# A change to a kernel

A Trainium2 kernel in raw Bass. Each change is traced through the code before it is run; then its result is given, and at the end why.

## The inputs

From the reference program:

~~~python
kernel_name = 'mk_early_fusion_d1_tok_img512_r4_073b1d'
~~~

The reference program's inputs, by name, type and shape:

~~~text
x: float32 [16, 3, 176, 208]
txt: float32 [16, 128, 128]
L0_tok_W: float32 [128, 768]
L0_tok_b: float32 [128]
L0_tok_cls_token: float32 [1, 1, 128]
L0_tok_pos_emb: float32 [1, 144, 1]
L0_attn_in_w: float32 [512, 128]
L0_attn_in_b: float32 [512]
L0_attn_conv_w: float32 [256, 1, 4]
L0_attn_conv_b: float32 [256]
L0_attn_xp_w: float32 [288, 256]
L0_attn_xp_b: float32 [288]
L0_attn_dt_w: float32 [256, 256]
L0_attn_dt_b: float32 [256]
L0_attn_A_log: float32 [256, 16]
L0_attn_D_skip: float32 [256]
L0_attn_out_w: float32 [128, 256]
L0_attn_out_b: float32 [128]
L0_attn_ln_g: float32 [128]
L0_attn_ln_b: float32 [128]
L0_ffn_Wr: float32 [128, 8]
L0_ffn_W1: float32 [8, 128, 512]
L0_ffn_b1: float32 [8, 512]
L0_ffn_W2: float32 [8, 512, 128]
L0_ffn_b2: float32 [8, 128]
~~~

## The kernel

This version passes the check below. Parts that the changes do not touch are left out, as marked.

~~~python
from contextlib import ExitStack
import concourse.bass as bass
from concourse import mybir
ALU = mybir.AluOpType
ACT = mybir.ActivationFunctionType
AX = mybir.AxisListType
F32 = mybir.dt.float32
BF16 = mybir.dt.bfloat16
I32 = mybir.dt.int32
P = 128
B = 16
NPATCH = 143
TI = NPATCH + 1
T = TI + 128
KT = 6
NH = 2
NS = 16
KC = 4
E = 8
FT = 4
# ... lines 21 to 24 left out
NG = B * T // UNIT
TILES = E * CAP // P
AHEAD = 3
ROW = P + E
SETS = 6
# ... lines 30 to 35 stand in the diff
NSTEP = NBITS // 2
S_GONE = -104.0
HEAD = 17
REST = T - HEAD
SEG = REST + 1
# ... lines 41 to 43 left out
V_INB, V_CB, V_DTIN, V_DTB, V_D, V_OUTB, V_LNG, V_LNB, V_EPS, V_LE, V_B1 = 0, 4, 6, 8, 10, 12, 13, 14, 15, 16, 17
NV = V_B1 + E * FT
def each_batch(eng, body):
    body(0, 0, True)
    body(1, 1, True)
    with eng.Fori(1, B // 2) as i:
        for s in range(2):
            body(i * 2 + s, s, False)
def pipelined(eng, *steps):
    lag = max(g for _, g in steps)
    start = lag + 2 + lag % 2
    def turn(i):
        for body, g in steps:
            if 0 <= i - g < B:
                body(i - g, (i - g) % 2)
    for i in range(start):
        turn(i)
    with eng.Fori(start // 2, B // 2) as k:
        for p in range(2):
            for body, g in steps:
                body(k * 2 + (p - g), (p - g) % 2)
    for i in range(B, B + lag):
        turn(i)
def freed(eng, sem, b, back, per=1):
    if not isinstance(b, int):
        eng.wait_ge(sem, b * per + (1 - back) * per)
    elif b >= back:
        eng.wait_ge(sem, min(b + 1 - back, B) * per)
def nothing(*_):
    pass
def build_program(nc, patches, txt, tokw, tok_rows, tok_cols, vecs, inw, convw, xpw, xprow, xpb, dtw, alog, outw, wr,
# ... lines 75 to 79 left out
    dt_tab = [nc.dram_tensor(f"dt_tab{g}", [P * NH, 2, QUAD, REST], F32, kind="Internal").ap()
              for g in range(B // QUAD)]
    carry_tab = nc.dram_tensor("carry_tab", [P * PAIRS, CARRY], F32, kind="Internal").ap()
    with ExitStack() as ctx:
        def sb(name, shape, dt=F32):
            return ctx.enter_context(nc.sbuf_tensor(name, shape, dt))
        def sem(name):
            return ctx.enter_context(nc.semaphore(name))
        psum = ctx.enter_context(nc.psum_tensor("psum", [P, 8 * 512], F32))
        bank = [psum[:, i * 512:(i + 1) * 512] for i in range(8)]
        WORK = 15232
        first = sb("first", [P, 2 * KT * TI + KT * P + 2 * NH * T])
        work = sb("work", [P, WORK])
        xn = sb("xn", [P, B, T])
        xs = sb("xs", [P, B, NH, T])
        dt = sb("dt", [P, B, NH, T])
        dtx = sb("dtx", [P, B, NH, T])
        vec = sb("vec", [P, NV])
        nvec = sb("nvec", [P, 2 * NH])
        ident = sb("ident", [P, P])
        tri = sb("tri", [P, P])
        meanm = sb("meanm", [P, P])
# ... lines 102 to 107 stand in the diff
        xprow_s = sb("xprow_s", [P, NH, NH * P])
        wdt = sb("wdt", [P, NH, NH * P])
        dt_bias = sb("dt_bias", [P, NH])
        dtw_s = sb("dtw_s", [P, NH, NH * P])
        outw_s = sb("outw_s", [P, NH, P])
        convw_s = sb("convw_s", [P, NH * KC])
        negA = sb("negA", [P, NH, NS])
        wr_s = sb("wr_s", [P, E])
        group = sb("group", [P, P])
        below = sb("below", [P, P])
        steps = sb("steps", [P, NSTEP, WAYS - 1], I32)
        lowx = sb("lowx", [P, P], BF16)
        def view(arr, off, *shape, rows=P, dtype=F32):
# ... lines 121 to 123 left out
            v = arr[0:rows, off:off + (size if dtype != BF16 else size // 2)]
            if dtype != F32:
                v = v.bitcast(dtype)
# ... lines 127 to 131 left out
        class Scratch:
            def __init__(self, off=B * T):
                self.off = off
            def take(self, *shape, **kw):
                size = 1
                for d in shape:
                    size *= d
                v = view(work, self.off, *shape, **kw)
                self.off += size if kw.get("dtype") != BF16 else size // 2
                assert self.off <= WORK, self.off
                return v
            def two(self, *shape, **kw):
                return [self.take(*shape, **kw) for _ in range(2)]
        def row(arr, b):
            return arr[:, bass.ds(b, 1), :].rearrange("p o t -> p (o t)")
        def both(arr, b):
            return arr[:, bass.ds(b, 1), :, :].rearrange("p o h t -> p (o h) t")
        stage_done = [sem(f"stage{k}_done") for k in range(3)]
# ... lines 150 to 152 left out
        passed = sem("passed")
        def apart(eng):
            eng.sem_inc(passed, 1)
        block = ctx.enter_context(nc.Block())
        class Norm:
            def __init__(self, name, src, dst, src_ok, m):
                self.src, self.dst, self.src_ok, self.turn = src, dst, src_ok, (self, 1)
                self.mean, self.cent, self.sq, self.var, self.log, self.rstd, self.out = (
                    sem(f"{name}_{n}") for n in ("mean", "cent", "sq", "var", "log", "rstd", "out"))
# ... lines 162 to 172 left out
            def act_square(self, b, s):
# ... lines 174 to 176 left out
                act.activation(self.sqb[s], row(self.dst, b), ACT.Square).then_inc(self.sq, 1)
            def act_rstd(self, b, s):
                act = nc.scalar
                act.wait_ge(self.var, b + 1)
                act.activation(self.logb[s], bank[6][:, 0:T], ACT.Ln, bias=vec[:, V_EPS:V_EPS + 1]).then_inc(
# ... lines 182 to 184 left out
                act.activation(self.rsb[s], self.logb[s], ACT.Exp, scale=-0.5).then_inc(self.rstd, 1)
            def dve_center(self, b, s):
# ... lines 187 to 190 left out
            def dve_scale(self, b, s):
# ... lines 192 to 194 left out
        (consts_in, late_in, tok_mm, tok_ev, in_mm, in_ev, conv_tap, conv_ok, c_exp, c_log, c_sig, x_ok, pads_ok,
         nvec_ok, negA_exp, negA_ok, h_saved) = (
            sem(n) for n in ("consts_in", "late_in", "tok_mm", "tok_ev", "in_mm", "in_ev", "conv_tap", "conv_ok",
                             "c_exp", "c_log", "c_sig", "x_ok", "pads_ok", "nvec_ok", "negA_exp", "negA_ok",
                             "h_saved"))
        batch_in = [sem(f"batch_in{s}") for s in range(2)]
# ... lines 201 to 203 left out
        dlog = [view(first, 2 * KT * TI + KT * P + i * NH * T, NH, T) for i in range(2)]
        tokr_s = m.take(P, rows=3)
        tokc_s = m.take(TI, rows=3)
        xpad = m.two(NH, T + KC - 1)
        norm_in = Norm("norm_in", hT, xn, tok_ev, m)
        EARLY = [(vec[:, :], vecs), (tokw_s, tokw), (tokr_s, tok_rows), (tokc_s, tok_cols), (meanm[:, :], mean_c),
                 (inw_s[:, :], inw), (convw_s[:, :], convw)]
        LATE = [(ident[:, :], ident_c), (xpw_s[:, :, :], xpw), (xprow_s[:, :, :], xprow), (xpb_s[:, :], xpb),
                (dtw_s[:, :, :], dtw), (negA[:, :, :], alog), (outw_s[:, :, :], outw), (wr_s[:, :], wr),
# ... lines 213 to 225 stand in the diff
                pe.wait_ge(late_in, 16 * len(LATE))
                for a in range(NH):
                    for k in range(NH):
                        mm = nc.tensor.matmul(bank[(4, 7)[a]][:, 0:NH * P], xprow_s[:, k, a * P:(a + 1) * P],
                                              dtw_s[:, k, :], start=(k == 0), stop=(k == NH - 1))
                    mm.then_inc(w_mm, 1)
                for h in range(NH):
                    for k in range(NH):
                        mm = nc.tensor.matmul(bank[1][:, h:h + 1], dtw_s[:, k, h * P:(h + 1) * P],
# ... lines 235 to 241 stand in the diff
                for k in range(NH):
                    mm = nc.tensor.matmul(bank[1][0:32, 0:T], xpw_s[:, k, :], both(xs, b)[:, k, :],
                                          start=(k == 0), stop=(k == NH - 1))
                mm.then_inc(xp_mm, 1)
            def steps(b, s):
                if isinstance(b, int) and b == 0:
                    setup()
                pe.wait_ge(x_ok, b + 1)
                freed(pe, dt_relu, b, 1, NH)
                for h in range(NH):
                    for k in range(NH):
                        mm = nc.tensor.matmul(bank[(4, 7)[h]][:, 0:T], wdt[:, k, h * P:(h + 1) * P],
                                              both(xs, b)[:, k, :], start=(k == 0), stop=(k == NH - 1))
                mm.then_inc(dt_mm, 1)
            return steps, rows
        def steps_act(act):
            def setup(b, s):
                if not (isinstance(b, int) and b == 0):
                    return
                act.wait_ge(late_in, 16 * len(LATE))
                nc.scalar.activation(negA[:, :, :], negA[:, :, :], ACT.Exp).then_inc(negA_exp, 1)
# ... lines 263 to 269 stand in the diff
                apart(act)
                for h in range(NH):
                    a = nc.scalar.activation(both(dt, b)[:, h, :], bank[(4, 7)[h]][:, 0:T], ACT.Abs,
                                             bias=dt_bias[:, h:h + 1])
                a.then_inc(dt_abs, 1)
            def sp_e(b, s):
                act.wait_ge(dt_abs, b + 1)
                apart(act)
                nc.scalar.activation(both(dt, b), both(dt, b), ACT.Exp, scale=-1.0).then_inc(dt_exp, 1)
            def sp_l(b, s):
                act.wait_ge(dt_exp, b + 1)
                freed(act, dt_ok, b, 2)
                apart(act)
                nc.scalar.activation(dlog[s], both(dt, b), ACT.Ln, bias=1.0).then_inc(dt_log, 1)
            def rows(b, s):
                act.wait_ge(xp_mm, b + 1)
                if not (isinstance(b, int) and b < 2):
# ... lines 287 to 298 stand in the diff
                    return
                nc.vector.memset(xhalf[:, :], 1.0).then_inc(xph_ok, 1)
# ... lines 301 to 306 stand in the diff
                nc.vector.tensor_tensor(dt_bias[:, :], bank[1][:, 0:NH], vec[:, V_DTB:V_DTB + NH],
                                        ALU.add).then_inc(bias_ok, 1)
                dve.wait_ge(negA_exp, 1)
                nc.vector.tensor_scalar(negA[:, :, :], negA[:, :, :], -1.0, None, ALU.mult).then_inc(negA_ok, 1)
            def relu(b, s):
                dve.wait_ge(dt_abs, b + 1)
                freed(dve, dt_ok, b, 2)
# ... lines 314 to 334 stand in the diff
                apart(dve)
                nc.vector.tensor_tensor(both(dt, b), dlog[s], drel[s], ALU.add).then_inc(dt_ok, 1)
            def times_x(b, s):
# ... lines 338 to 344 stand in the diff
                if b >= 2:
                    sp.wait_ge(tok_mm, b - 1)
                sp.dma_start(pat[s], patches[b]).then_inc(batch_in[s], 16)
                sp.dma_start(hT[:, b, TI:T], txt[:, b, :]).then_inc(batch_in[s], 16)
            def keep_rows(b):
                s, g, j = b % 2, b // QUAD, b % QUAD
                sp.wait_ge(bcf_ev, b + 1)
                sp.dma_start(bc_head[:, b, :], bcf[s][:, 0:HEAD]).then_inc(bc_kept[s], 16)
                for a in range(2):
                    sp.dma_start(bc_tab[g][:, a, j, :], bcf[s][a * NS:(a + 1) * NS, HEAD:T]).then_inc(bc_kept[s], 16)
            def keep_dt(b):
                g, j = b // QUAD, b % QUAD
                sp.wait_ge(dtx_ok, b + 1)
                for a, arr in enumerate((dt, dtx)):
                    sp.dma_start(dt_tab[g].rearrange("(p h) a j t -> p h a j t", h=NH)[:, :, a, j, :],
                                 arr[:, b, :, HEAD:T]).then_inc(dt_kept, 16)
# ... lines 361 to 370 left out
        def start_pe(pe):
            pe.wait_ge(consts_in, 16 * len(EARLY))
            def tok(b, s):
# ... lines 374 to 376 left out
                for k in range(KT):
                    mm = nc.tensor.matmul(bank[0][:, 0:TI], tokw_s[:, k, :], pat[s][:, k, :], start=False,
                                          stop=(k == KT - 1))
                mm.then_inc(tok_mm, 1)
            def inproj(b, s):
                pe.wait_ge(norm_in.out, b + 1)
                freed(pe, in_ev, b, 1)
                for h in range(NH):
                    mm = nc.tensor.matmul(bank[2 + h][:, 0:T],
                                          inw_s[:, h * P:(h + 1) * P], row(xn, b), start=True, stop=True)
                mm.then_inc(in_mm, 1)
            steps, rows = steps_pe(pe)
            pipelined(pe, (norm_in.pe_mean, 1), (tok, 0), (inproj, 3), (norm_in.pe_var, 1), (steps, 6), (rows, 6))
        def start_act(act):
# ... lines 391 to 395 left out
            def evict(b, s):
                act.wait_ge(tok_mm, b + 1)
                nc.scalar.copy(row(hT, b)[:, 0:TI], bank[0][:, 0:TI]).then_inc(tok_ev, 1)
            def pad(b, s):
                act.wait_ge(in_mm, b + 1)
                freed(act, conv_ok, b, 2)
                for h in range(NH):
# ... lines 403 to 408 stand in the diff
                nc.scalar.activation(both(dtx, b), both(xs, b), ACT.Exp, scale=-1.0).then_inc(c_exp, 1)
            def c_l(b, s):
                act.wait_ge(c_exp, b + 1)
                apart(act)
                nc.scalar.activation(both(dtx, b), both(dtx, b), ACT.Ln, bias=1.0).then_inc(c_log, 1)
            def c_s(b, s):
# ... lines 415 to 424 stand in the diff
            dve.wait_ge(consts_in, 16 * len(EARLY))
            nc.vector.tensor_scalar(nvec[:, :], vec[:, V_INB:V_INB + 2 * NH], -1.0, None, ALU.mult).then_inc(nvec_ok, 1)
# ... lines 427 to 450 stand in the diff
        m = Scratch(0)
        s_rowB, s_rowC = m.two(PAIRS // 2 * B * HEAD)
        s_mask = m.take(QUAD * SEG)
# ... lines 454 to 459 stand in the diff
        at += PAIRS * CARRY
        s_max, s_live, s_ones, s_cnt = (view(first, at + i * PAIRS, PAIRS) for i in range(4))
        at += 4 * PAIRS
        s_tab = view(first, at, PAIRS + 3)
        at += PAIRS + 3
# ... lines 465 to 469 left out
        s_idx = view(first, at + 16, 4, dtype=I32)
        s_jI = view(first, at + 20, 4, dtype=I32)
        at += 24
        live = view(first, at, PAIRS, rows=1, dtype=I32)
# ... lines 474 to 478 left out
        S = {n: sem(f"scan_{n}") for n in ("clip", "src", "out", "logsum", "inp", "state", "decay", "gate", "ltail",
                                           "htail", "wpad", "ysum", "added", "picked")}
        rows_in = [sem(f"scan_rows{i}") for i in range(5)]
        first_in = [sem(f"scan_first{g}") for g in range(B // QUAD)]
        packed = [sem(f"scan_packed{g}") for g in range(B // QUAD)]
        (s_set, s_masked, s_apad, s_flag, s_flagged, s_base, s_list, s_listed, s_tabbed, s_mine_in, s_skip) = (
            sem(n) for n in ("scan_set", "scan_mask", "scan_apad", "scan_flag", "scan_flagged", "scan_base", "scan_list",
# ... lines 486 to 490 left out
        def until(eng, name, value):
            if not isinstance(value, int) or value > 0:
                eng.wait_ge(S[name], value)
        class Head:
            def __init__(self, n):
                self.k = self.n = n
                self.w, self.L = n % 4, n % 2
                self.clips, self.used = 2 * n + 2, n + 1
            def flat(self, buf):
                return buf[:, 0:B * NH * HEAD]
# ... lines 501 to 515 stand in the diff
            def tail(self, a):
                return s_carry[:, self.n, :, a * B:(a + 1) * B].rearrange("p h b -> p b h")
            def last(self, buf):
                return self.flat(buf).rearrange("p (b h t) -> p b h t", h=NH, t=HEAD)[:, :, :, HEAD - 1]
        class Rest:
            def flat(self, buf):
                return buf
            def seg(self, buf):
                return buf.rearrange("p (s t) -> p s t", t=SEG)
            def body(self, buf):
                return self.seg(buf)[:, :, 1:]
            decays = body
            def pads(self, buf):
                return self.seg(buf)[:, :, 0]
        class First(Rest):
# ... lines 531 to 534 left out
                self.clips, self.chunk, self.used = clips + 3, chunk, chunk + 16
            def row(self, rows):
                g, j = self.i // 2, self.i % 2
                at = g // 2 * (NS // 2 * B * HEAD) + (g % 2 * 2 + j) * 2 * REST
                return rows[:, at:at + 2 * REST].rearrange("p (b o t) -> p b o t", b=2, o=1).to_broadcast(
# ... lines 540 to 545 stand in the diff
                return self.by_half(buf)[:, :, h, 1:]
            def tail(self, a):
                return s_carry[:, 0, :, a * B + 2 * self.i:a * B + 2 * self.i + 2].rearrange("p h b -> p b h")
            def pads(self, buf):
                return self.by_half(buf)[:, :, :, 0]
        class Pack(Rest):
# ... lines 552 to 556 left out
            def part(self, arr, a):
                return arr[:, self.region * QUAD:(self.region + 1) * QUAD, :, :].rearrange("p b h t -> p (b h t)")[
                    :, a * QUAD * REST:(a + 1) * QUAD * REST].rearrange("p (b t) -> p b t", b=QUAD)
            def sums(self, h, q):
                return bank[(4 if h and self.last else 6) + q][:, 0:2 * REST]
# ... lines 562 to 588 left out
        def scan_sync(sp):
# ... lines 590 to 608 left out
            sp.wait_ge(s_set, 6)
# ... lines 610 to 615 left out
        def scan_pe(pe):
# ... lines 617 to 620 left out
                nc.tensor.matmul(bank[7][:, L_ALL:L_ALL + 1], meanm[:, :], s_tab[:, PAIRS - 1:PAIRS], start=True,
                                 stop=True).then_inc(s_base, 1)
            def listed(value):
                pe.wait_ge(s_list, value)
                nc.tensor.matmul(bank[7][:, L_LIST:L_LIST + PAIRS + 3], s_hot, s_tab, start=True,
# ... lines 626 to 637 stand in the diff
                for q in range(2):
# ... lines 639 to 650 stand in the diff
                    if x.last and h:
                        until(pe, "added", x.chunk - 2)
                        until(pe, "decay", x.k + 1)
                    else:
                        until(pe, "added", x.chunk + (2 * h + q - 1))
                    b = x.g * QUAD + 2 * q
                    nc.tensor.matmul(x.sums(h, q), ident[:, :], xs[:, b:b + 2, h, HEAD:], start=True,
                                     stop=False)
                def add(h, q):
                    nc.tensor.matmul(x.sums(h, q), s_sel[h],
                                     x.body(s_w[x.w])[:, 2 * q:2 * q + 2, :], start=False,
                                     stop=True).then_inc(S["ysum"], 1)
# ... lines 663 to 689 left out
        def scan_act(act):
            act.wait_ge(h_saved, 16)
            def decay(x):
                until(act, "logsum", x.k + 1)
                until(act, "state", x.k)
                apart(act)
                nc.scalar.activation(x.decays(psA), x.decays(psU), ACT.Exp).then_inc(S["decay"], 1)
            def gate(x):
                until(act, "logsum", x.k + 1)
                until(act, "inp", x.k)
                apart(act)
                nc.scalar.activation(x.body(psG), x.body(s_L[x.L]), ACT.Tanh, scale=0.5,
                                     bias=vec[:, V_LE:V_LE + 1]).then_inc(S["gate"], 1)
            def log_tail(x):
                until(act, "logsum", x.k + 1)
                nc.scalar.copy(x.tail(0), x.last(s_L[x.L])).then_inc(S["ltail"], 1)
            def state_tail(x):
                until(act, "state", x.k + 1)
                nc.scalar.copy(x.tail(1), x.last(s_w[x.w])).then_inc(S["htail"], 1)
            def state_pads(x, used, mine):
                if mine is None:
                    until(act, "htail", 1)
                else:
                    act.wait_ge(s_mine_in, mine)
                until(act, "ysum", used)
                apart(act)
# ... lines 716 to 728 stand in the diff
                    apart(act)
                    b = x.g * QUAD + 2 * q
                    nc.scalar.copy(xs[:, b:b + 2, h, HEAD:], x.sums(h, q).rearrange(
                        "p (b t) -> p b t", b=2)).then_inc(S["added"], 1)
            def put(x, part):
# ... lines 734 to 740 left out
            act.wait_ge(s_set, 6)
# ... lines 742 to 779 left out
        def scan_dve(dve):
            dve.wait_ge(h_saved, 16)
            nc.vector.memset(s_mask, 1.0).then_inc(s_set, 1)
            dve.wait_ge(s_set, 1)
            x = Head(0)
            for buf in (s_mask, psA):
                nc.vector.memset(x.flat(buf).rearrange("p (s t) -> p s t", t=HEAD)[:, :, 0:1], 0.0).then_inc(s_set, 1)
            nc.vector.memset(s_ones, 1.0).then_inc(s_set, 1)
            nc.vector.memset(s_tab[:, PAIRS + 2:PAIRS + 3], 1.0).then_inc(s_set, 1)
            nc.vector.tensor_copy(s_carry[:, :, :, 2 * B], negA[:, :, :].rearrange("p h n -> p n h")).then_inc(s_set, 1)
            nc.vector.tensor_copy(s_tab[:, PAIRS + 1:PAIRS + 2], lane[:, 0:1]).then_inc(s_set, 1)
# ... lines 791 to 797 stand in the diff
                    dve.wait_ge(s_mine_in, mine)
                    nc.vector.tensor_copy(x.pads(psU), x.tail(0)).then_inc(S["clip"], 1)
                    dve.wait_ge(packed[x.g], filled)
                    nc.vector.tensor_scalar(x.body(psU), x.part(dt, 0), s_mine[:, 2 * B:2 * B + 1], LOG_FLOOR,
                                            ALU.mult, ALU.max).then_inc(S["clip"], 1)
                    return
                if isinstance(x, First):
                    until(dve, "ltail", 1)
                    nc.vector.tensor_copy(x.pads(psU), x.tail(0)).then_inc(S["clip"], 1)
                for h in range(NH):
                    nc.vector.tensor_scalar(x.log_half(psU, h), x.both(dt)[:, :, h, :], negA[:, h, x.n:x.n + 1],
                                            LOG_FLOOR, ALU.mult, ALU.max).then_inc(S["clip"], 1)
            def log_sum(x):
# ... lines 811 to 816 left out
                nc.vector.tensor_tensor_scan(x.flat(s_L[x.L]), x.flat(s_mask), x.flat(psU), 0.0, ALU.mult,
                                             ALU.add).then_inc(S["logsum"], 1)
            def gated(x):
                until(dve, "gate", x.k + 1)
                until(dve, "src", x.k + 1)
                nc.vector.scalar_tensor_tensor(x.body(s_w[x.w]), x.body(psG), 1.0, x.body(s_w[x.w]), ALU.add,
                                               ALU.mult).then_inc(S["inp"], 1)
            def state(x, pad=None):
# ... lines 825 to 828 left out
                nc.vector.tensor_tensor_scan(x.flat(s_w[x.w]), x.flat(psA), x.flat(s_w[x.w]), 0.0, ALU.mult,
                                             ALU.add).then_inc(S["state"], 1)
            def set_mask():
                until(dve, "logsum", NS)
                nc.vector.memset(Head(0).flat(s_mask).rearrange("p (s t) -> p s t", t=HEAD)[:, :, 0:1], 1.0).then_inc(
# ... lines 834 to 889 left out
            def list_sel():
                for h in range(NH):
                    nc.vector.tensor_scalar(s_sel[h], lowx[:, :], 1024.0 + 512.0 * h, col(X_V), ALU.add,
                                            ALU.is_equal).then_inc(S["picked"], 1)
# ... lines 894 to 933 left out
        def scan_pool(pool):
            def source_head(x):
# ... lines 936 to 938 left out
                nc.gpsimd.tensor_tensor(
                    x.flat(s_w[x.w]).rearrange("p (b h t) -> p b h t", h=NH, t=HEAD), dtx[:, :, :, 0:HEAD],
                    x.row(s_rowB), ALU.mult).then_inc(S["src"], 1)
            def source_first(x, used):
                pool.wait_ge(first_in[x.i // 2], 32)
                until(pool, "ysum", used)
                nc.gpsimd.tensor_tensor(x.by_half(s_w[x.w])[:, :, :, 1:], x.both(dtx), x.row(s_rowB),
                                        ALU.mult).then_inc(S["src"], 1)
            def source_pack(x, used, filled):
# ... lines 948 to 950 left out
                nc.gpsimd.tensor_tensor(x.body(s_w[x.w]), x.part(dt, 1), x.part(dtx, 0), ALU.mult).then_inc(
                    S["src"], 1)
            def out_head(x):
# ... lines 954 to 956 left out
                nc.gpsimd.tensor_tensor(w, w, x.row(s_rowC), ALU.mult).then_inc(S["out"], 1)
            def out_first(x):
                until(pool, "state", x.k + 1)
                w = x.by_half(s_w[x.w])[:, :, :, 1:]
                nc.gpsimd.tensor_tensor(w, w, x.row(s_rowC), ALU.mult).then_inc(S["out"], 1)
            def out_pack(x):
# ... lines 963 to 965 left out
                nc.gpsimd.tensor_tensor(w, w, x.part(dtx, 1), ALU.mult).then_inc(S["out"], 1)
# ... lines 967 to 1036 left out
        (z_mm, z_exp, z_log, z_sig, z_gate, yz_ok, o_mm, o_ok, aff_ok, h2_ok, lg_mm, lg_ev, h_back) = (
            sem(n) for n in ("z_mm", "z_exp", "z_log", "z_sig", "z_gate", "yz_ok", "o_mm", "o_ok", "aff_ok", "h2_ok",
# ... lines 1039 to 1044 left out
        def block_pe(pe):
            def z(b, s):
                freed(pe, z_gate, b, 2)
                for h in range(NH):
                    mm = nc.tensor.matmul(bank[2 * s + h][:, 0:T], inw_s[:, (NH + h) * P:(NH + h + 1) * P],
                                          row(xn, b), start=True, stop=True)
                mm.then_inc(z_mm, 1)
            def outproj(b, s):
                pe.wait_ge(yz_ok, b + 1)
                freed(pe, o_ok, b, 1)
                for k in range(NH):
                    mm = nc.tensor.matmul(bank[4][:, 0:T], outw_s[:, k, :], both(dtx, b)[:, k, :],
                                          start=(k == 0), stop=(k == NH - 1))
                mm.then_inc(o_mm, 1)
# ... lines 1059 to 1064 left out
        def block_act(act):
            nc.scalar.preload_act_table_set("natural_log_exp_and_others")
            def z_e(b, s):
                act.wait_ge(z_mm, b + 1)
                freed(act, z_gate, b, 2)
                for h in range(NH):
                    a = nc.scalar.activation(zsig[s][:, h, :], bank[2 * s + h][:, 0:T], ACT.Exp, scale=-1.0,
                                             bias=nvec[:, NH + h:NH + h + 1])
                a.then_inc(z_exp, 1)
            def z_l(b, s):
                act.wait_ge(z_exp, b + 1)
                nc.scalar.activation(zsig[s], zsig[s], ACT.Ln, bias=1.0).then_inc(z_log, 1)
            def z_s(b, s):
                act.wait_ge(z_log, b + 1)
                nc.scalar.activation(zsig[s], zsig[s], ACT.Exp, scale=-1.0).then_inc(z_sig, 1)
            def logits(b, s):
                act.wait_ge(lg_mm, b + 1)
                nc.scalar.copy(row(lg, b), bank[7][0:E, 0:T]).then_inc(lg_ev, 1)
# ... lines 1083 to 1102 left out
        def block_pool(pool):
# ... lines 1104 to 1107 left out
            def gate_y(b, s):
                pool.wait_ge(z_gate, b + 1)
                apart(pool)
                nc.gpsimd.tensor_tensor(both(dtx, b), both(dtx, b), both(xs, b), ALU.mult).then_inc(yz_ok, 1)
# ... lines 1112 to 1116 left out
        lg_moved, rt_thr, rt_pe, rt_dve, rt_act, probs_mm, probs_cp, probs_in, b2_in, w_in = (
            sem(n) for n in ("lg_moved", "rt_thr", "rt_pe", "rt_dve", "rt_act", "probs_mm", "probs_cp", "probs_in",
                             "b2_in", "w_in"))
        C = {n: sem(f"slot_{n}") for n in ("made", "base", "first", "diff", "step", "mm", "count", "idx")}
# ... lines 1121 to 1160 left out
        t_cp, t_mm, t_ev, t_st = ({n: sem(f"rows_{w}_{n}") for n in "xh"} for w in ("cp", "mm", "ev", "st"))
# ... lines 1162 to 1177 left out
        def group_ev(act, i, n=UNIT):
            for a in "xh":
# ... lines 1180 to 1183 left out
                nc.scalar.copy(trow[a][:, 0:n // P, :], bk[:, 0:n].rearrange("p (j c) -> p j c", c=P)).then_inc(
# ... lines 1185 to 1201 left out
        def route_pe(pe):
            n = [0]
            def mm(out_, lhsT, rhs, ve, ac=0):
# ... lines 1205 to 1213 left out
            nc.tensor.transpose(bank[4][0:1, 0:P], col(C_MAX), ident[:, :]).then_inc(rt_pe, 1)
# ... lines 1215 to 1242 left out
        def route_act(act):
# ... lines 1244 to 1246 left out
            nc.scalar.activation(prob, lgr, ACT.Exp, bias=col(C_NEG), accum_out=col(C_SUM)).then_inc(rt_act, 1)
            act.wait_ge(probs_mm, 1)
            whole = bank[0][:, 0:(KB - 1) * P].rearrange("p (k e b) -> p k b e", k=KB - 1, e=E)
            nc.scalar.copy(probs_t[:, 0:1, :, :].rearrange("p k b e -> p (k b) e"), whole[:, 0, :, :]).then_inc(
                probs_cp, 1)
            nc.scalar.copy(probs_t[:, 1:2, :, :].rearrange("p k b e -> p (k b) e"), whole[:, 1, :, :]).then_inc(
                probs_cp, 1)
            rest = T - (KB - 1) * P
            nc.scalar.copy(probs_t[0:rest, KB - 1:KB, :, :].rearrange("p k b e -> p (k b) e"),
                           bank[0][0:rest, (KB - 1) * P:KB * P].rearrange("p (e b) -> p b e", e=E)).then_inc(probs_cp, 1)
# ... lines 1257 to 1266 left out
            nc.scalar.copy(diff[:, 0:T], bank[5][:, 0:T]).then_inc(C["diff"], 1)
# ... lines 1268 to 1329 left out
        M = {n: sem(f"moe_{n}") for n in ("tr", "xe", "hid", "gelu", "out", "bias", "scaled")}
        gathered = [sem(f"gathered{i}") for i in range(3)]
        scattered = [sem(f"scattered{i}") for i in range(2)]
        def slot_bank(i):
            return bank[(7, 0, 1, 2)[i % 4] if i < AHEAD * TPU else 7]
        def reach_dve(dve, u):
# ... lines 1336 to 1339 left out
            if u >= 2:
                dve.wait_ge(C["mm"], TPU * (u - 1))
            nc.vector.tensor_scalar(reach[u % 2], iota, unit_base[:, u:u + 1], None, ALU.is_ge).then_inc(C["step"], 1)
        def slot_pe(pe, i):
# ... lines 1344 to 1350 left out
            nc.tensor.matmul(slot_bank(i)[:, 0:T + 1], reach[u % 2][:, j * P:(j + 1) * P], diff, start=True,
                             stop=True).then_inc(C["mm"], 1)
        def slot_dve(dve, i):
            at = slot_bank(i)
            dve.wait_ge(C["mm"], i + 1)
# ... lines 1356 to 1390 left out
        def moe_pe(pe):
# ... lines 1392 to 1405 left out
            def outputs(u, js):
                if u >= 2:
                    pe.wait_ge(M["bias"], u - 1)
                for j in js:
                    for f in range(FT):
                        if j == 0:
                            pe.wait_ge(M["gelu"], FT * u + f + 1)
                        mm = nc.tensor.matmul(bank[5 + u % 2][:, j * P:(j + 1) * P],
                                              hid[u % 2][:, f, j * P:(j + 1) * P],
                                              w2_s[:, u // 2, f * P:(f + 1) * P], start=(f == 0), stop=(f == FT - 1))
                if j == TPU - 1:
                    mm.then_inc(M["out"], 1)
# ... lines 1418 to 1436 left out
        def moe_act(act):
            def channels(u):
# ... lines 1439 to 1441 left out
                nc.scalar.copy(xe[u % 2], bank[4][:, 0:UNIT]).then_inc(M["xe"], 1)
            def gelu(u):
                if u >= 2:
                    act.wait_ge(M["out"], u - 1)
                for f in range(FT):
                    act.wait_ge(M["hid"], FT * u + f + 1)
                    nc.scalar.activation(hid[u % 2][:, f, :], bank[f][:, 0:UNIT], ACT.Gelu,
                                         bias=vec[:, V_B1 + u // 2 * FT + f:V_B1 + u // 2 * FT + f + 1]).then_inc(
# ... lines 1450 to 1455 left out
        def moe_dve(dve):
            def weigh(u):
# ... lines 1458 to 1460 left out
                nc.vector.tensor_tensor(
                    oute[u % 2], bank[5 + u % 2][:, 0:UNIT].rearrange("p (j c) -> p j c", c=P),
                    b2_s[:, u // 2:u // 2 + 1, :].to_broadcast([P, TPU, P]), ALU.add).then_inc(M["bias"], 1)
                dve.wait_ge(M["bias"], u + 1)
# ... lines 1465 to 1597 left out
~~~

## The check

Each version is built for the chip and then run in the instruction-level simulator with its race detector on. The run must end, and the outputs must be finite and agree with the reference within bounds. A version can fail by a data race, a semaphore race, a deadlock, NaN or inf, wrong values, a read of memory that it has not written, or a refusal by the build. The simulator fills memory that was never written with NaN and refuses most reads of bytes that still belong to an earlier tile.

## Change 1, to the kernel above

~~~diff
--- before.py
+++ after.py
@@ -30,6 +30,7 @@
 LOG_FLOOR = -13.815510557964274
 LOG_EPS_HALF = 9.210340371976184
 SERIES_BELOW = 1.0 / 128
+THIRD_ROOT = 3.0 ** -0.5
 KB = -(-T // P)
 NBITS = 30
 WAYS = 4
@@ -102,6 +103,7 @@
         xpb_s = sb("xpb_s", [32, 1])
         xhalf = sb("xhalf", [32, 1])
         xph = sb("xph", [32, 1])
+        series_at = sb("series_at", [P, 1])
         lane = sb("lane", [P, 2], BF16)
         inw_s = sb("inw_s", [P, 2 * NH * P])
         xpw_s = sb("xpw_s", [P, NH, 32])
@@ -213,13 +215,14 @@
                 (lane[:, :], place_c[:, 0:2]), (group[:, :], group_c), (below[:, :], below_c),
                 (steps[:, :, :], steps_c), (lowx[:, :], iota_c)]
         (w_mm, w_ev, bias_ok, xp_mm, bcf_ev, dt_mm, dt_abs, dt_exp, dt_log, dt_relu, dt_ser, dt_mask, dt_sel, dt_ok,
-         dtx_ok, xph_ok, y_ok) = (sem(n) for n in (
+         dtx_ok, xph_ok, tap_ok, ser_ok) = (sem(n) for n in (
              "w_mm", "w_ev", "bias_ok", "xp_mm", "bcf_ev", "dt_mm", "dt_abs", "dt_exp", "dt_log", "dt_relu",
-             "dt_ser", "dt_mask", "dt_sel", "dt_ok", "dtx_ok", "xph_ok", "y_ok"))
+             "dt_ser", "dt_mask", "dt_sel", "dt_ok", "dtx_ok", "xph_ok", "tap_ok",
+             "ser_ok"))
         bc_kept = [sem(f"bc_kept{s}") for s in range(2)]
         dt_kept = sem("dt_kept")
         drel = m.two(NH, T)
-        dser, dmask = m.take(NH, T), m.take(NH, T, dtype=I32)
+        dser, dmask = m.two(NH, T), m.take(NH, T, dtype=I32)
         bcf = [view(work, WORK - (2 - i) * T, T, rows=32) for i in range(2)]
         def steps_pe(pe):
             def setup():
@@ -235,7 +238,7 @@
                                               vec[:, V_DTIN + k:V_DTIN + k + 1], start=(k == 0), stop=(k == NH - 1))
                 mm.then_inc(w_mm, 1)
                 pe.wait_ge(w_ev, NH)
-                pe.wait_ge(bias_ok, 1)
+                pe.wait_ge(bias_ok, 2)
             def rows(b, s):
                 freed(pe, bcf_ev, b, 1)
                 apart(pe)
@@ -263,7 +266,7 @@
                 for a in range(NH):
                     act.wait_ge(w_mm, a + 1)
                     nc.scalar.copy(wdt[:, a, :], bank[(4, 7)[a]][:, 0:NH * P]).then_inc(w_ev, 1)
-                act.wait_ge(bias_ok, 1)
+                act.wait_ge(bias_ok, 2)
                 act.wait_ge(xph_ok, 3)
             def sp_a(b, s):
                 act.wait_ge(dt_mm, b + 1)
@@ -287,12 +290,13 @@
                     act.wait_ge(bc_kept[s], b * 24 - s * 24)
                 nc.scalar.activation(bcf[s], bank[1][0:32, 0:T], ACT.Identity, bias=xph[:, :],
                                      scale=xhalf[:, :]).then_inc(bcf_ev, 1)
-            def skip(b, s):
-                act.wait_ge(dtx_ok, b + 1)
-                for h in range(NH):
-                    nc.scalar.activation(both(xs, b)[:, h, :], both(xs, b)[:, h, :], ACT.Copy,
-                                         scale=vec[:, V_D + h:V_D + h + 1]).then_inc(y_ok, 1)
-            return setup, sp_a, sp_e, sp_l, rows, skip
+            def sp_q(b, s):
+                act.wait_ge(dt_exp, b + 1)
+                freed(act, dt_sel, b, 2)
+                apart(act)
+                nc.scalar.activation(dser[s], both(dt, b), ACT.Square, scale=THIRD_ROOT,
+                                     bias=series_at[:, :]).then_inc(dt_ser, 1)
+            return setup, sp_a, sp_e, sp_l, sp_q, rows
         def steps_dve(dve):
             def setup(b, s):
                 if not (isinstance(b, int) and b == 0):
@@ -301,6 +305,7 @@
                 dve.wait_ge(xph_ok, 1)
                 nc.vector.memset(xhalf[0:NS, :], 0.5).then_inc(xph_ok, 1)
                 dve.wait_ge(xph_ok, 2)
+                nc.vector.memset(series_at[:, :], -0.75 * THIRD_ROOT).then_inc(bias_ok, 1)
                 dve.wait_ge(late_in, 16 * len(LATE))
                 nc.vector.tensor_tensor(xph[:, :], xpb_s[:, :], xhalf[:, :], ALU.mult).then_inc(xph_ok, 1)
                 dve.wait_ge(w_mm, NH + 1)
@@ -314,21 +319,19 @@
                 for h in range(NH):
                     nc.vector.tensor_scalar(drel[s][:, h, :], bank[(4, 7)[h]][:, 0:T], dt_bias[:, h:h + 1], 0.0,
                                             ALU.add, ALU.max).then_inc(dt_relu, 1)
-            def series(b, s):
+            def small(b, s):
                 freed(dve, dt_sel, b, 1)
                 dve.wait_ge(dt_exp, b + 1)
-                nc.vector.tensor_scalar(dser, both(dt, b), 1.0 / 3, -0.5, ALU.mult, ALU.add).then_inc(dt_ser, 1)
                 nc.vector.tensor_scalar(dmask, both(dt, b), SERIES_BELOW, None, ALU.is_lt).then_inc(dt_mask, 1)
-            def series_end(b, s):
-                dve.wait_ge(dt_ser, 3 * b + 1)
-                nc.vector.tensor_tensor(dser, dser, both(dt, b), ALU.mult).then_inc(dt_ser, 1)
-                dve.wait_ge(dt_ser, 3 * b + 2)
-                nc.vector.scalar_tensor_tensor(dser, dser, 1.0, both(dt, b), ALU.add, ALU.mult).then_inc(dt_ser, 1)
-                dve.wait_ge(dt_ser, 3 * b + 3)
+            def series(b, s):
+                dve.wait_ge(dt_ser, b + 1)
+                nc.vector.scalar_tensor_tensor(dser[s], dser[s], 0.8125, both(dt, b), ALU.add, ALU.mult).then_inc(
+                    ser_ok, 1)
+                dve.wait_ge(ser_ok, b + 1)
                 dve.wait_ge(dt_mask, b + 1)
                 dve.wait_ge(dt_log, b + 1)
                 apart(dve)
-                nc.vector.copy_predicated(dlog[s], dmask, dser).then_inc(dt_sel, 1)
+                nc.vector.copy_predicated(dlog[s], dmask, dser[s]).then_inc(dt_sel, 1)
             def total(b, s):
                 dve.wait_ge(dt_sel, b + 1)
                 dve.wait_ge(dt_relu, NH * b + NH)
@@ -338,7 +341,7 @@
                 dve.wait_ge(dt_ok, b + 1)
                 apart(dve)
                 nc.vector.tensor_tensor(both(dtx, b), both(dt, b), both(xs, b), ALU.mult).then_inc(dtx_ok, 1)
-            return setup, relu, series, series_end, total, times_x
+            return setup, relu, small, series, total, times_x
         def start_sync(sp):
             def load(b):
                 s = b % 2
@@ -403,6 +406,12 @@
                     a = nc.scalar.activation(xpad[s][:, h, KC - 1:], bank[2 + h][:, 0:T], ACT.Identity,
                                              bias=vec[:, V_INB + h:V_INB + h + 1])
                 a.then_inc(in_ev, 1)
+            def tap(b, s):
+                act.wait_ge(in_ev, b + 1)
+                for h in range(NH):
+                    nc.scalar.activation(both(xs, b)[:, h, :], xpad[s][:, h, 0:T], ACT.Identity,
+                                         scale=convw_s[:, h * KC:h * KC + 1],
+                                         bias=vec[:, V_CB + h:V_CB + h + 1]).then_inc(tap_ok, 1)
             def c_e(b, s):
                 act.wait_ge(conv_ok, b + 1)
                 apart(act)
@@ -415,10 +424,10 @@
                 act.wait_ge(c_log, b + 1)
                 apart(act)
                 nc.scalar.activation(both(dtx, b), both(dtx, b), ACT.Exp, scale=-1.0).then_inc(c_sig, 1)
-            setup, sp_a, sp_e, sp_l, rows, skip = steps_act(act)
-            pipelined(act, (c_e, 5), (norm_in.act_square, 1), (c_l, 5), (evict, 0), (c_s, 5), (pad, 3),
-                      (norm_in.act_rstd, 1), (setup, 6), (sp_a, 6), (rows, 6), (sp_e, 6), (sp_l, 6),
-                      (skip, 9))
+            setup, sp_a, sp_e, sp_l, sp_q, rows = steps_act(act)
+            act.wait_ge(pads_ok, 2)
+            pipelined(act, (c_e, 5), (tap, 4), (norm_in.act_square, 1), (c_l, 5), (evict, 0), (c_s, 5), (pad, 3),
+                      (norm_in.act_rstd, 1), (setup, 6), (sp_a, 6), (rows, 6), (sp_e, 6), (sp_l, 6), (sp_q, 6))
         def start_dve(dve):
             for s in range(2):
                 nc.vector.memset(xpad[s][:, :, 0:KC - 1], 0.0).then_inc(pads_ok, 1)
@@ -427,24 +436,23 @@
             dve.wait_ge(pads_ok, 2)
             def conv(b, s):
                 dve.wait_ge(in_ev, b + 1)
-                for k in range(KC):
+                for k in range(1, KC):
                     for h in range(NH):
                         tap = convw_s[:, h * KC + k:h * KC + k + 1]
                         x_k, to = xpad[s][:, h, k:k + T], both(xs, b)[:, h, :]
-                        if k == 0:
-                            a = nc.vector.tensor_scalar(to, x_k, tap, vec[:, V_CB + h:V_CB + h + 1], ALU.mult,
-                                                        ALU.add)
+                        if k == 1:
+                            dve.wait_ge(tap_ok, b * NH + (h + 1))
                         else:
-                            dve.wait_ge(conv_tap, b * 7 + (NH * k + h - 1))
-                            a = nc.vector.scalar_tensor_tensor(to, x_k, tap, to, ALU.mult, ALU.add)
+                            dve.wait_ge(conv_tap, b * 5 + (NH * (k - 2) + h + 1))
+                        a = nc.vector.scalar_tensor_tensor(to, x_k, tap, to, ALU.mult, ALU.add)
                         a.then_inc(conv_ok if k == KC - 1 and h == NH - 1 else conv_tap, 1)
             def silu(b, s):
                 dve.wait_ge(c_sig, b + 1)
                 apart(dve)
                 nc.vector.tensor_tensor(both(xs, b), both(xs, b), both(dtx, b), ALU.mult).then_inc(x_ok, 1)
-            setup, relu, series, series_end, total, times_x = steps_dve(dve)
-            pipelined(dve, (relu, 7), (norm_in.dve_scale, 3), (series, 7), (norm_in.dve_center, 1),
-                      (series_end, 7), (conv, 4), (total, 7), (silu, 5), (times_x, 7), (setup, 6))
+            setup, relu, small, series, total, times_x = steps_dve(dve)
+            pipelined(dve, (relu, 7), (norm_in.dve_scale, 3), (small, 7), (norm_in.dve_center, 1),
+                      (series, 7), (conv, 4), (total, 7), (silu, 5), (times_x, 7), (setup, 6))
         def start_pool(pool):
             for dst, src in LATE:
                 pool.dma_start(dst, src).then_inc(late_in, 16)
@@ -454,6 +462,7 @@
         s_w = [m.take(QUAD * SEG) for _ in range(4)]
         s_hot = m.take(P)
         s_sel = m.two(P)
+        s_skipD = m.two(P)
         s_L = [view(first, i * QUAD * SEG, QUAD * SEG) for i in range(2)]
         at = 2 * QUAD * SEG
         s_carry = view(first, at, NS, NH, CARRY)
@@ -501,15 +510,12 @@
             body = flat
             def decays(self, buf):
                 return self.flat(buf).rearrange("p (s t) -> p s t", t=HEAD)[:, :, 1:]
-            def half(self, buf, q):
-                n = B * NH * HEAD // 2
-                return buf[:, q * n:(q + 1) * n]
             def log_half(self, buf, h):
                 return self.flat(buf).rearrange("p (b h t) -> p b h t", h=NH, t=HEAD)[:, :, h, :]
             def both(self, arr):
                 return arr[:, :, :, 0:HEAD]
-            def tokens(self, arr, q):
-                return arr[:, q * (B // 2):(q + 1) * (B // 2), :, 0:HEAD]
+            def tokens(self, arr, h):
+                return arr[:, :, h, 0:HEAD]
             def row(self, rows):
                 return rows[:, self.n * B * HEAD:(self.n + 1) * B * HEAD].rearrange(
                     "p (b o t) -> p b o t", b=B, o=1).to_broadcast([P, B, NH, HEAD])
@@ -540,6 +546,8 @@
                     [P, 2, NH, REST])
             def both(self, arr):
                 return arr[:, 2 * self.i:2 * self.i + 2, :, HEAD:]
+            def rest(self, arr, h):
+                return arr[:, 2 * self.i:2 * self.i + 2, h, HEAD:]
             def by_half(self, buf):
                 return buf.rearrange("p (b h t) -> p b h t", h=NH, t=SEG)
             def log_half(self, buf, h):
@@ -626,12 +634,13 @@
                                  stop=True).then_inc(s_listed, 1)
             def add_head(x):
                 if x.k == 0:
-                    for q in range(2):
-                        nc.tensor.matmul(bank[6 + q][:, 0:B * HEAD], ident[:, :], x.tokens(xs, q), start=True,
+                    pe.wait_ge(s_set, 10)
+                    for h in range(NH):
+                        nc.tensor.matmul(bank[6 + h][:, 0:B * HEAD], s_skipD[h], x.tokens(xs, h), start=True,
                                          stop=False)
                 until(pe, "out", x.k + 1)
-                for q in range(2):
-                    mm = nc.tensor.matmul(bank[6 + q][:, 0:B * HEAD], ident[:, :], x.half(s_w[x.w], q),
+                for h in range(NH):
+                    mm = nc.tensor.matmul(bank[6 + h][:, 0:B * HEAD], ident[:, :], x.log_half(s_w[x.w], h),
                                           start=False, stop=(x.k == NS - 1))
                 mm.then_inc(S["ysum"], 1)
             def add_first(x):
@@ -639,12 +648,10 @@
                     until(pe, "added", x.chunk + (q - 1))
                     if x.i == 0 and q:
                         pe.wait_ge(s_list, LIST_ALL)
-                    nc.tensor.matmul(bank[6 + q][:, 0:NH * REST], ident[:, :], xs[:, 2 * x.i + q, :, HEAD:],
-                                     start=True, stop=False)
+                    nc.tensor.matmul(bank[6 + q][:, 0:2 * REST], s_skipD[q], x.rest(xs, q), start=True, stop=False)
                 until(pe, "out", x.k + 1)
                 for q in range(2):
-                    nc.tensor.matmul(bank[6 + q][:, 0:NH * REST], ident[:, :],
-                                     x.body(s_w[x.w])[:, q * NH:(q + 1) * NH, :], start=False,
+                    nc.tensor.matmul(bank[6 + q][:, 0:2 * REST], ident[:, :], x.log_half(s_w[x.w], q), start=False,
                                      stop=True).then_inc(S["ysum"], 1)
             def add_pack(x):
                 def before(h, q):
@@ -716,13 +723,13 @@
                 nc.scalar.copy(x.pads(s_w[x.w]), x.tail(1)).then_inc(S["wpad"], 1)
             def put_head(x):
                 until(act, "ysum", x.used)
-                for q in range(2):
-                    nc.scalar.copy(x.tokens(xs, q), bank[6 + q][:, 0:B * HEAD].rearrange(
-                        "p (b h t) -> p b h t", h=NH, t=HEAD)).then_inc(S["added"], 1)
+                for h in range(NH):
+                    nc.scalar.copy(x.tokens(xs, h), bank[6 + h][:, 0:B * HEAD].rearrange(
+                        "p (b t) -> p b t", t=HEAD)).then_inc(S["added"], 1)
             def put_first(x, q):
                 until(act, "ysum", x.chunk + (q + 15))
-                nc.scalar.copy(xs[:, 2 * x.i + q, :, HEAD:], bank[6 + q][:, 0:NH * REST].rearrange(
-                    "p (h t) -> p h t", h=NH)).then_inc(S["added"], 1)
+                nc.scalar.copy(x.rest(xs, q), bank[6 + q][:, 0:2 * REST].rearrange(
+                    "p (b t) -> p b t", b=2)).then_inc(S["added"], 1)
             def put_pack(x, h):
                 for q in range(2):
                     until(act, "ysum", x.chunk + (2 * h + q + 15))
@@ -791,7 +798,10 @@
             dve.wait_ge(s_set, 7)
             nc.vector.tensor_scalar(tri[:, :], lowx[:, :], s_tab[:, PAIRS + 1:PAIRS + 2], None, ALU.is_gt).then_inc(
                 s_set, 1)
-            dve.wait_ge(s_set, 8)
+            for h in range(NH):
+                nc.vector.tensor_scalar(s_skipD[h], ident[:, :], vec[:, V_D + h:V_D + h + 1], None,
+                                        ALU.mult).then_inc(s_set, 1)
+            dve.wait_ge(s_set, 10)
             def clip(x, mine=None, filled=None):
                 until(dve, "decay", x.k)
                 if isinstance(x, Pack):
~~~

### Trace

1. The hunks, in order.
- THIRD_ROOT: a constant.
- series_at: new SBUF tensor [P,1].
- y_ok leaves the semaphore list; tap_ok and ser_ok join. dser becomes two [NH,T] buffers in `work`.
- PE setup and ACT setup wait bias_ok at 2 instead of 1.
- ACT skip (xs times D) is removed; sp_q (Square into dser[s]) is added.
- DVE setup memsets series_at. series/series_end become small/series.
- ACT tap computes the k=0 convolution tap; the ACT pipeline changes, with maximum lag 6 instead of 9.
- DVE conv starts at k=1 with 5 conv_tap increments per batch.
- s_skipD: two [P,P] views in the scan scratch.
- Head and First accumulate per half h into banks 6 and 7, using s_skipD for the first matmul; put_head and put_first follow.
- scan_dve makes s_skipD and raises s_set to 10.

2. Space. T=144+128=272. In `work`, dser adds 544 words. Printed start-phase takes from 4352 are tokr 128, tokc 144, xpad 2*550, drel 1088, dser 1088, dmask 544, plus the Norm buffers (their takes are left out). With three pairs of T words for Norm, the end is about 10076, well below bcf at 15232-544=14688. Scan scratch: s_rowB and s_rowC 2*16*16*17=8704 (PAIRS taken as NS*NH=32), s_mask 4*256=1024, s_w 4096, s_hot 128, s_sel 256, s_skipD 256, giving 14464 of 15232. It fits and stays below bcf.

SBUF total: first 3584, work 15232, xn 4352, xs, dt and dtx 8704 each make 49280 words, or 197120 bytes. The small tensors add about 3224 words, or 12896 bytes. That is 210016 bytes against about 212992 (208 KiB usable by the Trainium skill's SBUF page). series_at adds 4 bytes before any padding, so about 2.9 KB remains.

3. Semaphore y_ok: does any wait lose its partner? The printed text has none outside the removed lines. Many scan lines are left out and cannot be judged. What y_ok counted was the scaled write of xs by ACT, and that write is gone. The last start-phase write of xs is now DVE silu, with x_ok, and PE waits `x_ok, b + 1` up to 16 in steps before it reaches the scan.

4. series_at. DVE writes it with `then_inc(bias_ok, 1)`; dt_bias makes 2. Both increments come from DVE, and both printed waiters ask for 2, so neither can pass on the first increment alone. ACT setup waits 2 at turn 6, and sp_q(0) follows it in that same turn. The bytes are written before the read.

5. sp_q arithmetic. Square(e/√3 - 0.75/√3) = (e-0.75)²/3 = e²/3 - e/2 + 0.1875. Adding 0.8125 gives 1 - e/2 + e²/3; times e this is e - e²/2 + e³/3, the old series. Rounding is on a value near 1, so relative error stays at fp32 level. The bias is a [P,1] pointer operand, legal for ACTIVATE.

6. sp_q ordering. It waits `dt_exp, b + 1`, then dt_sel ≥ b-1. For b=2 that is 1, so copy_predicated(0) has finished with dser[0]. b=0 and 1 wait for nothing. Series waits `dt_ser, b + 1`, one increment per batch, matching. Could total overwrite dt[b] while sp_q reads it? total waits `dt_sel, b + 1`, and that lies behind dt_ser. The in-place product has its own wait, `ser_ok, b + 1`, before copy_predicated, as a VectorE read-after-write needs. dmask stays single, and small waits dt_sel ≥ b.

7. tap. xpad columns 0..2 come from DVE memsets; `act.wait_ge(pads_ok, 2)` stands before the pipeline. Columns 3.. come from pad(b) at turn b+3; tap(b) runs at turn b+4 and waits `in_ev, b + 1`. Reuse: pad(b+2) waits conv_ok ≥ b+1, and conv(b) waited tap_ok 2b+1 and 2b+2, so tap's reads are over. The write of xs[b] is that row's first.

8. conv counts. Per batch: k=1 gives two conv_tap increments, k=2 two, k=3 h=0 one, total 5; k=3 h=1 goes to conv_ok. Waits at b=0: k=2 needs 1 and 2; k=3 needs 3 and 4. Each names the same half's preceding tap. At b=15 they are 76 to 79, with 75 from earlier batches. The k=1 waits are tap_ok 2b+h+1, up to 32, and ACT makes 32 in all.

9. pipelined for ACT: lag 6 gives start 8, Fori(4,8), then turns 16 to 21. In the loop the least b for lag 6 is 2, so int branches for b=0 and 1 ran at turns 6 and 7. Slot (p-g)%2 equals b%2.

Deadlock? ACT turn i: c_e(i-5) needs conv from DVE turn i-1; tap(i-4) needs ACT's own turn i-1; square needs centre, which comes before series in DVE turn i; sp_q(i-6) needs series(i-8), DVE turn i-1. DVE turn i: series(i-7) needs sp_q(i-7), ACT turn i-1; conv(i-4) needs tap, early in ACT turn i; silu(i-5) needs c_s, which precedes pad and needs centre only. ACT setup at turn 6 needs bias_ok 2 from DVE setup, which needs negA_exp, raised earlier in ACT setup. No cycle appears.

10. s_skipD. s_set: mask 1, two memsets 3, ones 4, s_tab 5, carry 6, lane 7, tri 8, then 9 and 10. PE waits `s_set, 10` before the first read. ident came by late_in, on which DVE waited. A diagonal lhsT gives D_p·x_p on each partition, per half. Its bytes, 14208 to 14464, lie clear of bcf, whose DMA might linger.

11. Head matmuls. x.tokens(xs,h) is [P,16,17]=272; log_half of s_w is [P,16,17] in the same b,t order, and source_head writes (b h t). Bank 6+h, 272 fp32, fits. put_head reshapes 272 as (b t) into the same view. `start=True` falls once per bank.

12. First. rest(xs,q) is [P,2,255]=510 columns, within 512; log_half gives by_half[:, :, h, 1:], 510. put_first waits ysum chunk+q+15 (chunk 2 at i=0: 17, 18), one increment per q. It writes half q of batches 2i and 2i+1 only after PE's reads of both halves: PE issues both `start=True` matmuls before the first matmul that raises ysum for this tile. Bank 6 is refilled at added ≥ chunk-1, after its put.

Pack still uses ident. Does it miss the skip term? It reads xs[..., HEAD:], which First rewrote with D·x already summed for all of i=0..7. A Pack right behind First waits added ≥ chunk-1 for q=0, so only First's q=1 put may be outstanding, on h=1; its h=0, q=1 read waits for chunk.

13. Start-to-scan overlap. dmask may now reach into s_w[0], which Pool writes. The readers of dser and dmask are DVE instructions ahead of times_x and dtx_ok. source_head needs dtx, but its waits are left out. Sync's keep_dt waits dtx_ok before later row loads.

14. Weighing. No printed line yields a fault. The riskiest new access is ACT's tap write to xs under DVE's accumulating taps, closed by `dve.wait_ge(tap_ok, b * NH + (h + 1))`. The residual risk is unseen lines: another use of y_ok, or Pool's first wait. The forecast is a pass.

Verdict before the run: it passes the check (chance of passing: 85 in 100).

### Result

The version passed the check. It also gave the right result on a Trainium2 chip.

## Why change 1 passed

A near version failed with a semaphore race:

~~~text
SemaphoreRace: Activation (I-2398) increments semaphore 140:dt_ser from 2 to 3 and is not ordered after DVE (I-4088)'s wait for it >= 2, which can be met by DVE (I-4085) (incremented it to 2) and also by this update: on hardware the wait may pass after either.
~~~

From that version to this one (the hunks that bear on the fault; 5 others are left out):

~~~diff
--- before.py
+++ after.py
@@ -216,7 +216,8 @@
                 (steps[:, :, :], steps_c), (lowx[:, :], iota_c)]
         (w_mm, w_ev, bias_ok, xp_mm, bcf_ev, dt_mm, dt_abs, dt_exp, dt_log, dt_relu, dt_ser, dt_mask, dt_sel, dt_ok,
-         dtx_ok, xph_ok, tap_ok) = (sem(n) for n in (
+         dtx_ok, xph_ok, tap_ok, ser_ok) = (sem(n) for n in (
              "w_mm", "w_ev", "bias_ok", "xp_mm", "bcf_ev", "dt_mm", "dt_abs", "dt_exp", "dt_log", "dt_relu",
-             "dt_ser", "dt_mask", "dt_sel", "dt_ok", "dtx_ok", "xph_ok", "tap_ok"))
+             "dt_ser", "dt_mask", "dt_sel", "dt_ok", "dtx_ok", "xph_ok", "tap_ok",
+             "ser_ok"))
         bc_kept = [sem(f"bc_kept{s}") for s in range(2)]
         dt_kept = sem("dt_kept")
@@ -324,8 +325,8 @@
                 nc.vector.tensor_scalar(dmask, both(dt, b), SERIES_BELOW, None, ALU.is_lt).then_inc(dt_mask, 1)
             def series(b, s):
-                dve.wait_ge(dt_ser, 2 * b + 1)
+                dve.wait_ge(dt_ser, b + 1)
                 nc.vector.scalar_tensor_tensor(dser[s], dser[s], 0.8125, both(dt, b), ALU.add, ALU.mult).then_inc(
-                    dt_ser, 1)
-                dve.wait_ge(dt_ser, 2 * b + 2)
+                    ser_ok, 1)
+                dve.wait_ge(ser_ok, b + 1)
                 dve.wait_ge(dt_mask, b + 1)
                 dve.wait_ge(dt_log, b + 1)
~~~

The easiest break was a counter shared by two engines in the series. ACT's `sp_q` makes dser and DVE then multiplies it in place. Because `freed(act, dt_sel, b, 2)` waits for nothing at b = 0 and 1, ACT may finish Square for batch 1 before DVE's product for batch 0.

In the near version both engines incremented dt_ser. DVE's wait `2 * b + 2` is 2 at b = 0, meant for Square(0) plus product(0). Square(0) plus Square(1) also make 2, so `copy_predicated` could start before the product had landed. The message names this: the DVE wait for >= 2, DVE I-4085 raising the count to 2, and Activation I-2398 as the other update. Square(0) makes 1 and product(0) makes 2, so the ACT update from 2 to 3 is Square(1).

The passing version gives each producer its own semaphore. Only ACT raises dt_ser, in batch order, so `dve.wait_ge(dt_ser, b + 1)` means Square(b) is done. Only DVE raises ser_ok, so `dve.wait_ge(ser_ok, b + 1)` means product(b) is done.

The deciding rule comes from the message: no unordered increment may also satisfy a wait. The second wait is needed because the Trainium skill's VectorE page says the automatic DRAIN after every DVE op does not make a same-engine read-after-write safe. The chip result is given for the passing version; none is given for the near version.

The trace in hindsight. The forecast was right. Step 6 decided it: dt_ser has "one increment per batch, matching", and the in-place product has its own `ser_ok, b + 1`. It did not say that ACT can be a batch ahead, which is why a count shared by both engines is ambiguous here; step 4 made the single-engine argument only for bias_ok.

Step 9 is false where c_s "needs centre only": in ACT's order evict precedes c_s and waits `act.wait_ge(tok_mm, b + 1)`, and c_s itself waits c_log. Its reason for `bias_ok` is also off: DVE setup waits `negA_exp` only after its second `bias_ok` increment, so that wait does not gate ACT's; the second increment waits on late_in and on w_mm from PE. The no-cycle conclusion stands by the result.

Step 2's Norm buffers and PAIRS, step 3's absent y_ok waits and step 13's Pool wait rested on left-out lines. The pass shows that the layout builds and that the simulated run, with its race detector, found no fault at y_ok or at Pool's wait; it does not show the Norm sizes or PAIRS themselves. The chip result was also right.

To carry over. When one stage of a DVE chain moves to another engine, check whether both engines now increment the same semaphore and whether the new producer can run a batch ahead; if so, a count meant for the later stage can be met by the next batch's first stage.
